# Two cross-attention layers over text and image-prompt tokens, with residuals

A Trainium2 kernel in raw Bass, and a series of changes to it. Each change is traced through the code, then its result is given.

`keys_and_values` forms keys, values and Gram matrices for all batches from fp16 high and low parts, eight batches per chunk and two slots, and stores them in DRAM. `attention` then walks `TURN` on every compute engine, with both layers in flight for neighbouring batches. Each PSUM step has a bank in a ring of `RING = 8`; a bank's `filled` semaphore counts tensor-engine results and its `freed` semaphore counts the reads that release it. The sync engine loads inputs, keys and values, the scalar engine takes exponentials and high parts, and the vector and pool engines take maxima, low parts, clears and residuals. Counted semaphores, computed per batch by `Batch.reached` and `Ring.wait`, order all of them.

## The inputs

The reference program's inputs, by name, type and shape:

~~~text
x: float32 [64, 256, 320]
ctx_2048: float32 [64, 77, 512]
fside_S_0: float32 [256]
L0_xattn_Wq: float32 [320, 320]
L0_xattn_Wk: float32 [320, 512]
L0_xattn_Wv: float32 [320, 512]
L0_xattn_Wk_ip: float32 [320, 512]
L0_xattn_Wv_ip: float32 [320, 512]
L0_xattn_Wo: float32 [320, 320]
L0_xattn_bo: float32 [320]
L1_xattn_W_q: float32 [320, 320]
L1_xattn_W_k: float32 [512, 320]
L1_xattn_W_v: float32 [512, 320]
L1_xattn_W_k_ip: float32 [512, 320]
L1_xattn_W_v_ip: float32 [512, 320]
L1_xattn_W_out: float32 [320, 320]
L1_xattn_b_out: float32 [320]
~~~

## The kernel

This version passes the check below. Parts that the changes do not touch are left out, as marked.

~~~python
from contextlib import ExitStack
import numpy as np
import concourse.bass as bass
from concourse import mybir
F32 = mybir.dt.float32
F16 = mybir.dt.float16
I32 = mybir.dt.int32
ACT = mybir.ActivationFunctionType
ALU = mybir.AluOpType
AX_X = mybir.AxisListType.X
P = 128
B, S, C = 64, 256, 320
E = 512
H = 20
D = C // H
T = 77
IP = 4
TXT = (T, T - IP)
GH = 4
G = H // GH
HALF = GH * D
SC = S // P
EC = E // P
CC = [(0, 128), (128, 128), (256, 64)]
PAIR = 2
NP = H // PAIR
EF = 4
VW = (D + 1, D + 1 + T)
QH = 5
NQ = H // QH
AV = (SC, SC * NQ)
SM = float(D) ** -0.5
EPS = 1e-12
GS = 1.0 / 64
WS = 64.0
RING = 8
MAGIC = 0x5F3759DF
NEWTON = 3
CB = 8
CT = CB * T
HB = CB // 2
HT = HB * T
VT = [(k, min(P, CT - k)) for k in range(0, CT, P)]
KV_USES = ([("k", l, c, half) for l in (0, 1) for c in range(len(CC)) for half in (0, 1)]
           + [("v", l, k, 0) for l in (0, 1) for k in range(len(VT))] + [("g", 1, 0, half) for half in (0, 1)])
KU = len(KV_USES)
KV_STORES = 2 * len(CC) + 2 * 2 + 1
class Batch:
    def __init__(self, i, off=0):
        self.i, self.off = i, off
        self.fixed = isinstance(i, int)
    def at(self, each, k):
        if each == 1:
            return self.i + (self.off + k)
        return self.i * each + (self.off * each + k)
    def index(self):
        return self.i + self.off
    def reached(self, eng, sem, each, k):
        if self.fixed and self.at(each, k) <= 0:
            return
        eng.wait_ge(sem, self.at(each, k))
def merge(a, b):
    out, j = [], 0
# ... lines 64 to 68 left out
    return out + b[j:]
def steps_of(layer, off, text):
    out = []
    for word in text.split():
# ... lines 73 to 82 left out
TURN = turn_steps()
IN_PSUM = ("q", "s", "m", "t", "a", "pt", "ip", "x", "o")
FIRST_ALIKE = 3
class Ring:
    def __init__(self):
        used = [s for s in TURN if s[2] in IN_PSUM]
        self.on = [used[r::RING] for r in range(RING)]
        self.of = {(l, f"{name}{n}"): (k % RING, k // RING, off) for k, (l, off, name, n) in enumerate(used)}
    def bank(self, layer, use):
        return self.of[layer, use][0]
    def order(self, layer, use):
        r, k, off = self.of[layer, use]
        return k - off * len(self.on[r])
    def done(self, r, turn, k):
        def there(t, steps):
            return sum(0 <= t + off < B for _, off, _, _ in steps)
        return sum(there(t, self.on[r]) for t in range(-1, turn)) + there(turn, self.on[r][:k])
    def wait(self, eng, sems, b, layer, use, more):
        r, k, off = self.of[layer, use]
        shift = b.off - off
        if b.fixed:
            if 0 <= b.i + b.off and self.done(r, b.i + shift, k) + more > 0:
                eng.wait_ge(sems[r], self.done(r, b.i + shift, k) + more)
            return
        assert shift in (0, -1)
        each = len(self.on[r])
        eng.wait_ge(sems[r], b.i * each + ((shift - FIRST_ALIKE) * each + self.done(r, FIRST_ALIKE, k) + more))
def inverse_root(eng, done, sq, y, t):
    done(eng.tensor_scalar(y.bitcast(I32), sq.bitcast(I32), 1, None, ALU.logical_shift_right))
    done(eng.tensor_scalar(y.bitcast(I32), y.bitcast(I32), -1.0, float(MAGIC), ALU.mult, ALU.add))
# ... lines 113 to 116 left out
def keys_and_values(nc, psum, ctx, ctxip, wk, wv, wq, wo, wk_ip, wv_ip, k_dram, v_dram, g_dram, vip_dram, wqs, wos,
                    rnorm4):
    both = (0, 1)
    PAIRS = B // CB // 2
    with ExitStack() as stack:
        def sb(name, shape, dt=F32):
            return stack.enter_context(nc.sbuf_tensor(name, shape, dt))
        def sem(name):
            return stack.enter_context(nc.semaphore(name))
# ... lines 126 to 148 left out
        vst = [sb(f"vst{l}", [P, 2, len(VT), 2, C], F16) for l in both]
        gst = sb("gst", [P, 2, CB, 2, T], F16)
        s_raw = {name: sem(f"raw_{name}_loaded") for name in order}
        s_ip = sem("ip_loaded")
        s_zero = sem("tails_cleared")
        s_wh, s_wl = sem("weights_high"), sem("weights_low")
        s_ctx = [sem(f"context_loaded{slot}") for slot in (0, 1)]
        s_ch, s_cl = sem("context_high"), sem("context_low")
        s_filled, s_high, s_freed = sem("kv_filled"), sem("kv_high"), sem("kv_freed")
        s_stored = [sem(f"kv_stored{slot}") for slot in (0, 1)]
        s_ipsq, s_ipf, s_vip, s_chain = sem("ip_squares"), sem("ip_filled"), sem("vip_read"), sem("ip_chain")
        s_last = sem("vip_stored")
        def pairs(eng, chunk):
            for slot in (0, 1):
                chunk(Batch(0), slot)
            with eng.Fori(1, PAIRS) as i:
                for slot in (0, 1):
                    chunk(Batch(i), slot)
        block = stack.enter_context(nc.Block())
        @block.sync
        def _(sp):
            def load_weight(name, src):
                if name[0] in "kv":
                    sp.dma_start(raw[name][:], src.rearrange("(k p) n -> p k n", p=P)).then_inc(s_raw[name], 16)
                else:
                    sp.dma_start(raw[name][:, 0:2, :], src[0:256, :].rearrange("(k p) n -> p k n", p=P))\
                      .then_inc(s_raw[name], 16)
                    sp.dma_start(raw[name][0:64, 2, :], src[256:320, :]).then_inc(s_raw[name], 16)
            def load_context(b, slot):
                src = ctx[:, bass.DynSlice(b.i * (2 * CT) + slot * CT, CT)].rearrange("(k p) n -> p k n", p=P)
                b.reached(sp, s_cl, 2, slot + 1 - 2)
                sp.dma_start(cx[:, slot, :, :], src).then_inc(s_ctx[slot], 16)
            def store(b, slot):
                batch = b.i * (2 * CB) + slot * CB
                token = b.i * (2 * CT) + slot * CT
                b.reached(sp, s_freed, 2 * KU, (slot + 1) * KU)
                for l in both:
                    for c, (c0, m) in reversed(list(enumerate(CC))):
                        dst = k_dram[l][:, c0:c0 + m, bass.DynSlice(token, CT)].rearrange("h c n -> c h n")
                        sp.dma_start(dst, kst[l][0:m, slot, c, :, :]).then_inc(s_stored[slot], 16)
                    full = len(VT) - 1
                    dst = v_dram[l][bass.DynSlice(token, full * P), :].rearrange("(k p) n -> p k n", p=P)
                    sp.dma_start(dst, vst[l][:, slot, 0:full, :, :].rearrange("p k h n -> p k (h n)"))\
                      .then_inc(s_stored[slot], 16)
                    dst = v_dram[l][bass.DynSlice(token + full * P, VT[-1][1]), :]
                    sp.dma_start(dst, vst[l][0:VT[-1][1], slot, full, :, :].rearrange("p h n -> p (h n)"))\
                      .then_inc(s_stored[slot], 16)
                dst = g_dram[bass.DynSlice(batch, CB), :, :].rearrange("b t n -> t b n")
                sp.dma_start(dst, gst[0:TXT[1], slot, :, :, :].rearrange("t b h n -> t b (h n)")).then_inc(s_stored[slot], 16)
            source = {"k0": wk[0], "k1": wk[1], "ki": wk_ip, "v0": wv[0], "v1": wv[1], "q0": wq[0], "q1": wq[1],
                      "o0": wo[0], "o1": wo[1]}
            load_weight("k0", source["k0"])
            load_context(Batch(0), 0)
            for name in order[1:5]:
                load_weight(name, source[name])
            load_context(Batch(0), 1)
            for name in order[5:]:
                load_weight(name, source[name])
            sp.dma_start(wvi[:], wv_ip.rearrange("(k p) n -> p k n", p=P)).then_inc(s_ip, 16)
            sp.dma_start(ctxip_sb[:], ctxip.rearrange("(k p) n -> p k n", p=P)).then_inc(s_ip, 16)
            store(Batch(0), 0)
            store(Batch(0), 1)
            with sp.Fori(1, PAIRS) as i:
                for slot in (0, 1):
                    load_context(Batch(i), slot)
                for slot in (0, 1):
                    store(Batch(i), slot)
            sp.wait_ge(s_vip, 2)
            for k in range(2):
                sp.dma_start(vip_dram[k * P:(k + 1) * P, :], vip[:, k, :]).then_inc(s_last, 16)
            sp.wait_ge(s_last, 32)
            for slot in (0, 1):
                sp.wait_ge(s_stored[slot], 16 * KV_STORES * PAIRS)
        @block.tensor
        def _(pe):
            def three(out, parts):
                for n, (a, b) in enumerate(parts):
                    mm = pe.matmul(out, a, b, start=(n == 0), stop=(n == len(parts) - 1))
                return mm
            def products(wname, c0, m, rhs):
                w = split[wname]
                return [(w[:, hw, k, c0:c0 + m], rhs(hc, k)) for k in range(EC) for hw, hc in ((0, 0), (1, 0), (0, 1))]
            def chunk(b, slot):
                b.reached(pe, s_cl, 2, slot + 1)
                parts = (ch, cl)
                for u, (kind, l, c, half) in enumerate(KV_USES):
                    b.reached(pe, s_freed, 2 * KU, slot * KU + u + 1 - RING)
                    if b.fixed and slot == 0 and kind != "g":
                        pe.wait_ge(s_wl, {"k": (1, 3), "v": (4, 5)}[kind][l])
                    r = u % RING
                    cols = slice(half * HT, (half + 1) * HT)
                    if kind == "k":
                        c0, m = CC[c]
                        o = psum[0:m, r, 0:HT].rearrange("p (b t) -> p b t", t=T)
                        def tokens(t0, t1):
                            def of(h, k):
                                return parts[h][:, slot, k, cols].rearrange("p (b t) -> p b t", t=T)[:, :, t0:t1]
                            return of
                        mm = three(o[:, :, 0:TXT[l]], products(f"k{l}", c0, m, tokens(0, TXT[l])))
                        if l:
                            mm = three(o[:, :, TXT[1]:], products("ki", c0, m, tokens(TXT[1], T)))
                    elif kind == "v":
                        k0, m = VT[c]
                        w = split[f"v{l}"]
                        mm = three(psum[0:m, r, 0:C],
                                   [(parts[hc][:, slot, k, k0:k0 + m], w[:, hw, k, :])
                                    for k in range(EC) for hc, hw in ((0, 0), (0, 1), (1, 0))])
                    else:
                        for j in range(HB):
                            t0 = half * HT + j * T
                            mm = three(psum[0:TXT[1], r, j * T:(j + 1) * T],
                                       [(parts[h1][:, slot, k, t0:t0 + TXT[1]], parts[h2][:, slot, k, t0:t0 + T])
                                        for k in range(EC) for h1, h2 in ((0, 0), (0, 1), (1, 0))])
                    mm.then_inc(s_filled, 1)
            pairs(pe, chunk)
            pe.wait_ge(s_freed, KU * (B // CB))
            pe.wait_ge(s_ipsq, 2)
            pe.wait_ge(s_ip, 32)
            for j in range(2):
                for k in range(EC):
                    mm = pe.matmul(psum[:, j, 0:C], ctxip_sb[:, k, j * P:(j + 1) * P], wvi[:, k, :],
                                   start=(k == 0), stop=(k == EC - 1))
                mm.then_inc(s_ipf, 1)
            for k in range(EC):
                mm = pe.matmul(psum[:, 2, 0:B * IP], ones[:], ipsq[:, k, :], start=(k == 0), stop=(k == EC - 1))
            mm.then_inc(s_ipf, 1)
        def result(kind, l, c, half, slot):
            if kind == "k":
                m = CC[c][1]
                return [kst[l][0:m, slot, c, h, half * HT:(half + 1) * HT] for h in both], m, HT, 1 / WS
            if kind == "v":
                m = VT[c][1]
                return [vst[l][0:m, slot, c, h, :] for h in both], m, C, 1 / WS
            return [gst[0:TXT[1], slot, half * HB:(half + 1) * HB, h, :] for h in both], TXT[1], HT, GS
        def source_of(kind, m, n, u):
            o = psum[0:m, u % RING, 0:n]
            return o.rearrange("p (b t) -> p b t", t=T) if kind == "g" else o
        @block.scalar
        def _(act):
            for n, name in enumerate(order):
                act.wait_ge(s_raw[name], 16 if name[0] in "kv" else 32)
                if name == "q0":
                    act.wait_ge(s_zero, 4)
                t = split[name]
                act.activation(t[:, 0, :, :], raw[name][:], ACT.Copy, scale=WS).then_inc(s_wh, 1)
            def chunk(b, slot):
                b.reached(act, s_stored[slot], 16 * KV_STORES, 0)
                for u, (kind, l, c, half) in enumerate(KV_USES):
                    (high, _), m, n, scale = result(kind, l, c, half, slot)
                    b.reached(act, s_filled, 2 * KU, slot * KU + u + 1)
                    act.activation(high, source_of(kind, m, n, u), ACT.Copy, scale=scale).then_inc(s_high, 1)
            pairs(act, chunk)
            for j in range(2):
                act.wait_ge(s_ipf, j + 1)
                act.activation(vip[:, j, :], psum[:, j, 0:C], ACT.Copy).then_inc(s_vip, 1)
        @block.vector
        def _(dve):
            for n, name in enumerate(order):
                dve.wait_ge(s_wh, n + 1)
                t = split[name]
                dve.scalar_tensor_tensor(t[:, 1, :, :], raw[name][:], WS, t[:, 0, :, :], ALU.mult, ALU.subtract)\
                   .then_inc(s_wl, 1)
            dve.memset(ones[:], 1.0).then_inc(s_ipsq, 1)
            def chunk(b, slot):
                for u, (kind, l, c, half) in enumerate(KV_USES):
                    (high, low), m, n, scale = result(kind, l, c, half, slot)
                    b.reached(dve, s_high, 2 * KU, slot * KU + u + 1)
                    dve.scalar_tensor_tensor(low, source_of(kind, m, n, u), scale, high, ALU.mult, ALU.subtract)\
                       .then_inc(s_freed, 1)
            pairs(dve, chunk)
            dve.wait_ge(s_ip, 32)
            dve.tensor_tensor(ipsq[:], ctxip_sb[:], ctxip_sb[:], ALU.mult).then_inc(s_ipsq, 1)
            count = [0]
            def done(ins):
                count[0] += 1
                ins.then_inc(s_chain, 1)
                dve.wait_ge(s_chain, count[0])
            dve.wait_ge(s_ipf, 3)
            done(dve.tensor_scalar(ipss[:], psum[:, 2, 0:B * IP], EPS * EPS, None, ALU.max))
            inverse_root(dve, done, ipss[:], ipy[:], ipt[:])
            done(dve.tensor_scalar(rnorm4[:].rearrange("p b n -> p (b n)"), ipy[:], 4.0, None, ALU.mult))
        @block.gpsimd
        def _(pool):
            for l in both:
                for name in (f"q{l}", f"o{l}"):
                    pool.memset(raw[name][64:P, 2, :], 0.0).then_inc(s_zero, 1)
            pool.wait_ge(s_zero, 4)
            pool.memset(one[:], 1.0).then_inc(s_zero, 1)
            pool.wait_ge(s_zero, 5)
            def chunk(b, slot):
                b.reached(pool, s_ctx[slot], 16, 16)
                b.reached(pool, s_filled, 2 * KU, (slot - 1) * KU)
                pool.tensor_tensor(ch[:, slot, :, :], cx[:, slot, :, :],
                                   one[:].unsqueeze(2).to_broadcast([P, EC, CT]), ALU.mult).then_inc(s_ch, 1)
                b.reached(pool, s_ch, 2, slot + 1)
                pool.tensor_tensor(cl[:, slot, :, :], cx[:, slot, :, :], ch[:, slot, :, :], ALU.subtract)\
                    .then_inc(s_cl, 1)
            pairs(pool, chunk)
def attention(nc, psum, x, mask, bias, ident_d, ipmask_d, ind_d, k_dram, v_dram, g_dram, vip_dram, wqs, wos, rnorm4,
              out):
    both = (0, 1)
    with ExitStack() as stack:
        def sb(name, shape, dt=F32):
            return stack.enter_context(nc.sbuf_tensor(name, shape, dt))
        def sem(name):
            return stack.enter_context(nc.semaphore(name))
# ... lines 355 to 395 left out
        def pair(name):
            return [sem(f"{name}{l}") for l in both]
# ... lines 398 to 419 left out
        SEMD = 14 + 3 * NEWTON
        KB_LOADS = 2 * GH
        def bank(l, use):
            return psum[:, ring.bank(l, use), :]
        def previous(b):
            return Batch(b.i, b.off - 1)
        def wait_fill(eng, l, b, use, before=False):
            ring.wait(eng, filled, previous(b) if before else b, l, use, 1)
        def wait_free(eng, l, b, use, reads=()):
            latest = {ring.bank(l, use): (ring.order(l, use), use, 0)}
            for other in reads:
                r, k = ring.bank(l, other), ring.order(l, other) + 1
                if r not in latest or latest[r][0] < k:
                    latest[r] = (k, other, 1)
            for _, other, more in latest.values():
                ring.wait(eng, freed, b, l, other, more)
        def fill_sem(l, use):
            return filled[ring.bank(l, use)]
        def wait_read(eng, l, b, use, before=False):
            ring.wait(eng, freed, previous(b) if before else b, l, use, 1)
        def free_sem(l, use):
            return freed[ring.bank(l, use)]
        def low_parts(eng, l, b, p):
            n = TXT[l]
            wait_read(eng, l, b, f"t{p}")
            eng.tensor_tensor(el[l][0:n, p * PAIR:(p + 1) * PAIR, :],
                              ef[l][0:n, p % EF, :].rearrange("t (h s) -> t h s", s=S),
                              eh[l][0:n, p * PAIR:(p + 1) * PAIR, :], ALU.subtract).then_inc(s_el[p % 2][l], 1)
        def turns(eng, turn):
            for i in range(-1, FIRST_ALIKE):
                turn(i)
            with eng.Fori(FIRST_ALIKE, B - 1) as i:
                turn(i)
            for i in range(B - 1, B + 2):
                turn(i)
        def program(eng, steps):
            def turn(i):
                for layer, off, name, n in TURN:
                    if name in steps and (not isinstance(i, int) or 0 <= i + off < B):
                        steps[name](layer, Batch(i, off), n)
            turns(eng, turn)
        dve_clears = [kb[0], kb[1], mneg[0], vh[0], vl[0], eh[0], el[0], vh[1], vl[1], mneg[1]]
        pool_clears = [xin[0], xin[1], at[0], at[1], eh[1], el[1]]
        DVE_CLEARS = len(dve_clears) + 3
        POOL_CLEARS = len(pool_clears) + 1
        WEIGHTS = 9
        block = stack.enter_context(nc.Block())
        @block.sync
        def _(sp):
# ... lines 469 to 477 left out
            def load_x(b):
                b.reached(sp, s_xl[0], 1, 0)
                b.reached(sp, s_res[0], 3, 0)
                src = x[bass.DynSlice(b.index(), 1), :, :].rearrange("a c s -> (a c) s")
                sp.dma_start(xin[0][:, 0:2, :], src[0:256, :].rearrange("(k p) s -> p k s", p=P)).then_inc(s_x, 16)
                sp.dma_start(xin[0][0:64, 2, :], src[256:320, :]).then_inc(s_x, 16)
            def load_keys(l, b):
                src = k_dram[l].rearrange("h (g j d) n -> j d (h g) n", g=G, j=GH)
                tokens = bass.DynSlice(b.index() * T, T)
                wait_fill(sp, l, b, f"t{NP - 1}", before=True)
                for j in reversed(range(GH)):
                    for r, parts in ((0, 2), (1, 1)):
                        p0 = r * HALF + j * D
                        dst = kb[l][p0:p0 + D, j, 0:parts, :, :].rearrange("p h g t -> p (h g) t")
                        sp.dma_start(dst, src[j, :, 0:parts * G, tokens]).then_inc(s_kb[l], 16)
            def load_values(l, b):
                src = v_dram[l][bass.DynSlice(b.index() * T, T), :]
                b.reached(sp, s_v[l], 2, 0)
                sp.dma_start(vst[l][:].rearrange("t h n -> t (h n)"), src).then_inc(s_vst[l], 16)
            def load_gram(b):
                b.reached(sp, s_gr, 2, 0)
                src = g_dram[bass.DynSlice(b.index(), 1), :, :].rearrange("b t n -> (b t) n")
                sp.dma_start(gst[0:TXT[1], :, :].rearrange("t h n -> t (h n)"), src).then_inc(s_gst, 16)
            def load_vip(b):
                b.reached(sp, s_vb, 1, 0)
                src = vip_dram[bass.DynSlice(b.index() * IP, IP), :]
                sp.dma_start(viprow[:], src.unsqueeze(0).to_broadcast([H, IP, C])).then_inc(s_viprow, 16)
            def store(b):
                wait_read(sp, 1, b, "o2")
                dst = out[bass.DynSlice(b.index(), 1), :, :].rearrange("a c s -> (a c) s")
                sp.dma_start(dst[0:256, :].rearrange("(k p) s -> p k s", p=P), outt[:, 0:2, :]).then_inc(s_store, 16)
                sp.dma_start(dst[256:320, :], outt[0:64, 2, :]).then_inc(s_store, 16)
            sp.wait_ge(s_zero_dve, 2)
            sp.wait_ge(s_zero_pool, 1)
            for l in both:
                sp.dma_start(kb[l][HALF:P, :, 1, :, :], ind_d.rearrange("p (j g t) -> p j g t", j=GH, g=G))\
                  .then_inc(s_ind, 16)
            def turn(i):
                def there(off):
                    return not isinstance(i, int) or 0 <= i + off < B
                if there(-1):
# ... lines 519 to 533 left out
        def _(pe):
            pe.wait_ge(s_w, 16 * WEIGHTS)
            pe.wait_ge(s_ind, 32)
            pe.wait_ge(s_zero_dve, DVE_CLEARS)
            pe.wait_ge(s_zero_pool, POOL_CLEARS)
            def project_split(o, w, c0, m, xparts):
                parts = [(w[0:kk, hw, k, c0:c0 + m], xparts[0:kk, hx, k, :])
                         for k, (_, kk) in enumerate(CC) for hw, hx in ((0, 0), (1, 0), (0, 1))]
                for n, (a, b) in enumerate(parts):
                    mm = pe.matmul(o, a, b, start=(n == 0), stop=(n == len(parts) - 1))
                return mm
            def query(l, b, c):
                c0, m = CC[c]
                wait_free(pe, l, b, f"q{c}")
                b.reached(pe, s_xl[l], 1, 1)
                project_split(bank(l, f"q{c}")[0:m, 0:S], wqs[l], c0, m, xs[l]).then_inc(fill_sem(l, f"q{c}"), 1)
            def scores(l, b, n):
                s, g = divmod(n, G)
                use = f"s{n}"
                wait_free(pe, l, b, use, [f"q{g // 2}"])
                b.reached(pe, s_kb[l], 16 * KB_LOADS, 16 * KB_LOADS)
                o = bank(l, use)[:, 0:GH * T].rearrange("p (h t) -> p h t", t=T)
                q = qs[l][:, g, s * P:(s + 1) * P]
                mm = pe.matmul(o, q, kb[l][:, :, 0, g, :], start=True, stop=(l == 0))
                if l:
                    mm = pe.matmul(o, q[0:HALF, :], kb[l][0:HALF, :, 1, g, :], start=False, stop=True)
                mm.then_inc(fill_sem(l, use), 1)
            def turn_max(l, b, n):
                wait_free(pe, l, b, "m0", [] if l else [f"s{k}" for k in range(SC * G)])
                if l:
                    b.reached(pe, s_mr, SC * G, SC * G)
                o = bank(l, "m0").bitcast(F16)
                for s in range(SC):
                    mm = pe.transpose(o[:, s * P:(s + 1) * P], mneg[l][:, s, :], ident16[:])
                mm.then_inc(fill_sem(l, "m0"), 1)
            def turned_scores(l, b, p):
                use = f"t{p}"
                wait_free(pe, l, b, use, ["m0"])
                b.reached(pe, s_qm[l], 1, 1)
                if p * PAIR >= GH:
                    b.reached(pe, s_ms[l], 1, 1)
                for j in range(PAIR):
                    g, hj = divmod(p * PAIR + j, GH)
                    o = bank(l, use)[0:TXT[l], j * S:(j + 1) * S]
                    pe.matmul(o, kb[l][:, hj, 0, g, 0:TXT[l]], qs[l][:, g, :], start=True, stop=False)
                    mm = pe.matmul(o, kb[l][:, hj, 1, g, 0:TXT[l]], qm[l][:, g, :], start=False, stop=True)
                mm.then_inc(fill_sem(l, use), 1)
            def attend(l, b, n):
                use = f"a{n}"
                s, q = divmod(n, NQ) if l else (n, 0)
                heads = range(q * QH, (q + 1) * QH) if l else range(H)
                wait_free(pe, l, b, use, [f"t{p}" for p in range(heads[0] // PAIR, heads[-1] // PAIR + 1)])
                for odd in (0, 1):
                    b.reached(pe, s_el[odd][l], NP // 2, (heads[-1] // PAIR + 2 - odd) // 2)
                b.reached(pe, s_v[l], 2, 2)
                if l:
                    b.reached(pe, s_gr, 2, 2)
                w = VW[l]
# ... lines 592 to 598 left out
            def turn_probs(l, b, n):
                wait_free(pe, l, b, "pt0")
                b.reached(pe, s_pip, 1, 1)
                for s in range(SC):
                    mm = pe.transpose(bank(l, "pt0")[0:H * IP, s * P:(s + 1) * P],
                                      pip[:, s, :, :].rearrange("p h n -> p (h n)"), ident[:])
                mm.then_inc(fill_sem(l, "pt0"), 1)
            def attend_ip(l, b, s):
                use = f"ip{s}"
                wait_free(pe, l, b, use, ["pt0"])
                b.reached(pe, s_vb, 1, 1)
                pe.matmul(bank(l, use)[:, 0:C], pt[:, s * P:(s + 1) * P], vbip[:],
                          start=True, stop=True).then_inc(fill_sem(l, use), 1)
            def turn_attended(l, b, c):
                wait_free(pe, l, b, f"x{c}", [f"{'ip' if l else 'a'}{s}" for s in range(SC)])
                for s in range(SC):
                    mm = pe.transpose(bank(l, f"x{c}")[:, s * P:(s + 1) * P], at[l][:, s, c * P:(c + 1) * P], ident[:])
                mm.then_inc(fill_sem(l, f"x{c}"), 1)
            def project(l, b, c):
                c0, m = CC[c]
                wait_free(pe, l, b, f"o{c}", [f"x{k}" for k in range(3)])
                project_split(bank(l, f"o{c}")[0:m, 0:S], wos[l], c0, m, att[l]).then_inc(fill_sem(l, f"o{c}"), 1)
            program(pe, {"q": query, "s": scores, "m": turn_max, "t": turned_scores, "a": attend, "pt": turn_probs,
                         "ip": attend_ip, "x": turn_attended, "o": project})
        @block.scalar
        def _(act):
            act.wait_ge(s_zero_dve, DVE_CLEARS)
            act.wait_ge(s_zero_pool, POOL_CLEARS)
            def query(l, b, c):
                wait_fill(act, l, b, f"q{c}")
                wait_fill(act, l, b, f"t{NP - 1}", before=True)
                for j in range(CC[c][1] // HALF):
                    act.activation(qs[l][0:HALF, 2 * c + j, :], bank(l, f"q{c}")[j * HALF:(j + 1) * HALF, 0:S],
                                   ACT.Copy, scale=SM / WS).then_inc(s_qh[l], 1)
            def scores(l, b, n):
                if l == 0:
                    return
                s, g = divmod(n, G)
                b.reached(act, s_mx, SC * G, n + 1)
                wait_read(act, 1, b, f"a{AV[1] - 1}", before=True)
                b.reached(act, s_semd, SEMD, 0)
                o = bank(l, f"s{n}")[:, 0:GH * T].rearrange("p (h t) -> p h t", t=T)
                act.activation(sip[:, s, g * GH:(g + 1) * GH, :], o[:, :, TXT[1]:T], ACT.Copy).then_inc(s_sip, 1)
                for j in range(GH):
                    h = g * GH + j
                    ins = act.activation(est[:, s, h, :], o[:, j, 0:TXT[1]], ACT.Exp, bias=nm[:, s, h:h + 1])
                ins.then_inc(free_sem(l, f"s{n}"), 1)
            def turn_max(l, b, n):
                wait_fill(act, l, b, "m0")
                wait_fill(act, l, b, f"t{NP - 1}", before=True)
                act.activation(qm[l][HALF:P, 0, :], bank(l, "m0").bitcast(F16)[HALF:P, 0:S], ACT.Copy)\
                   .then_inc(free_sem(l, "m0"), 1)
            def turned_scores(l, b, p):
                use = f"t{p}"
                wait_fill(act, l, b, use)
                b.reached(act, s_el[p % 2][l], NP // 2, p // 2 + 1 - EF // 2)
                n = TXT[l]
                act.activation(ef[l][0:n, p % EF, :], bank(l, use)[0:n, :], ACT.Exp)
                wait_fill(act, l, b, f"a{AV[l] - 1}", before=True)
                act.activation(eh[l][0:n, p * PAIR:(p + 1) * PAIR, :],
                               bank(l, use)[0:n, :].rearrange("t (h s) -> t h s", s=S), ACT.Exp)\
                   .then_inc(free_sem(l, use), 1)
            def attend(l, b, n):
                if l == 0:
                    return
                s, q = divmod(n, NQ)
                wait_fill(act, l, b, f"a{n}")
                b.reached(act, s_at0, 1, 0)
                o = bank(l, f"a{n}")[:, 0:QH * VW[1]].rearrange("p (h w) -> p h w", w=VW[1])
                act.activation(ust[:, s, q * QH:(q + 1) * QH, :], o[:, :, 0:D + 1], ACT.Copy)
                act.activation(ast[:, s, q * QH:(q + 1) * QH, :], o[:, :, D + 1 + TXT[1]:], ACT.Copy).then_inc(s_ast, 1)
            def fused_exp(l, b, n):
                if n != NEWTON + 2:
                    return
                b.reached(act, s_semd, SEMD, SEMD - 3)
                act.activation(fu[:], fu[:], ACT.Exp).then_inc(s_fe, 1)
            def turn_probs(l, b, n):
                wait_fill(act, l, b, "pt0")
                act.activation(pt[:], bank(l, "pt0")[0:H * IP, 0:S], ACT.Copy).then_inc(free_sem(l, "pt0"), 1)
            def turn_attended(l, b, c):
                m = CC[c][1]
                wait_fill(act, l, b, f"x{c}")
                act.activation(att[l][0:m, 0, c, :], bank(l, f"x{c}")[0:m, 0:S], ACT.Copy).then_inc(s_ath[l], 1)
            program(act, {"q": query, "s": scores, "m": turn_max, "t": turned_scores, "a": attend, "sem": fused_exp,
                          "pt": turn_probs, "x": turn_attended})
        @block.vector
        def _(dve):
            for t in dve_clears:
                dve.memset(t[:], 0.0).then_inc(s_zero_dve, 1)
            dve.wait_ge(s_zero_dve, len(dve_clears))
            for l in both:
                dve.memset(vh[l][0:TXT[l], :, D:D + 1], 1.0).then_inc(s_zero_dve, 1)
            dve.wait_ge(s_w, 16 * WEIGHTS)
            dve.tensor_copy(ident16[:], ident[:]).then_inc(s_zero_dve, 1)
            dve.wait_ge(s_zero_dve, DVE_CLEARS)
            dve.wait_ge(s_zero_pool, POOL_CLEARS)
            def split_input(l, b, n):
                if l == 0:
                    b.reached(dve, s_x, 32, 32)
                else:
                    for c in range(3):
                        wait_read(dve, 0, b, f"o{c}")
                wait_fill(dve, l, b, "q2", before=True)
                dve.tensor_copy(xs[l][:, 0, :, :], xin[l][:]).then_inc(s_xh[l], 1)
            def gram(l, b, n):
                b.reached(dve, s_gst, 16, 16)
                wait_fill(dve, l, b, f"a{AV[l] - 1}", before=True)
                for h, t in enumerate((vh[1], vl[1])):
                    dve.tensor_copy(t[0:TXT[1], :, D + 1:],
                                    gst[0:TXT[1], h, :].unsqueeze(1).to_broadcast([TXT[1], H, T])).then_inc(s_gr, 1)
            def query(l, b, c):
                groups = CC[c][1] // HALF
# ... lines 711 to 716 left out
                if c == 2:
                    wait_fill(dve, l, b, f"t{NP - 1}", before=True)
                    dve.tensor_copy(qm[l][0:HALF, :, :], qs[l][0:HALF, :, :]).then_inc(s_qm[l], 1)
            def scores(l, b, n):
                s, g = divmod(n, G)
                wait_fill(dve, l, b, f"s{n}")
                wait_fill(dve, l, b, "m0", before=True)
                o = bank(l, f"s{n}")[:, 0:GH * T].rearrange("p (h t) -> p h t", t=T)[:, :, 0:TXT[l]]
                m = mneg[l][:, s, HALF + g * GH:HALF + (g + 1) * GH]
                dve.tensor_reduce(m, o, AX_X, ALU.max, negate=True).then_inc(s_mr if l else free_sem(l, f"s{n}"), 1)
                if l:
                    wait_read(dve, l, b, f"s{n}", before=True)
                    b.reached(dve, s_mr, SC * G, n + 1)
                    dve.tensor_copy(nm[:, s, g * GH:(g + 1) * GH], m).then_inc(s_mx, 1)
            def turn_max(l, b, n):
                wait_read(dve, l, b, "m0")
                dve.tensor_copy(qm[l][HALF:P, 1:, :], qm[l][HALF:P, 0:1, :].to_broadcast([HALF, G - 1, S]))\
                   .then_inc(s_ms[l], 1)
            def turned_scores(l, b, p):
                if p % 2 == 0:
                    low_parts(dve, l, b, p)
            def attend(l, b, n):
                if l == 0:
                    wait_fill(dve, l, b, f"a{n}")
                    o = bank(l, f"a{n}")[:, 0:H * VW[0]].rearrange("p (h w) -> p h w", w=VW[0])
                    wait_read(dve, l, b, f"a{n}", before=True)
                    dve.reciprocal(rd[0][:, n, :], o[:, :, D]).then_inc(s_rd[0], 1)
                    b.reached(dve, s_rd[0], SC, n + 1)
                    wait_fill(dve, l, b, "x2", before=True)
                    dve.tensor_tensor(at[0][:, n, 0:C].rearrange("p (h d) -> p h d", d=D), o[:, :, 0:D],
                                      rd[0][:, n, :].unsqueeze(2).to_broadcast([P, H, D]), ALU.mult)\
# ... lines 748 to 757 left out
            def semantic(l, b, n):
                def after(k):
                    b.reached(dve, s_semd, SEMD, k)
# ... lines 761 to 803 left out
                else:
                    wait_fill(dve, l, b, "x2", before=True)
                    b.reached(dve, s_rd[1], 1, 1)
                    dve.tensor_tensor(at[1][:, :, 0:C].rearrange("p s (h d) -> p s h d", d=D), ust[:, :, :, 0:D],
# ... lines 808 to 814 left out
                    dve.tensor_tensor(fm[:], fm[:], mask_sb[:].unsqueeze(2).to_broadcast([P, SC, H]), ALU.mult)\
                       .then_inc(s_semd, 1)
                    wait_fill(dve, l, b, "pt0", before=True)
                    after(SEMD)
                    dve.tensor_tensor(pip[:].rearrange("p s h n -> p (s h) n"), fuv, fmb, ALU.mult).then_inc(s_pip, 1)
            def attend_ip(l, b, s):
                wait_fill(dve, l, b, f"ip{s}")
                b.reached(dve, s_at0, 1, 1)
                dve.tensor_tensor(at[1][:, s, 0:C], bank(l, f"ip{s}")[:, 0:C], at[1][:, s, 0:C], ALU.add)\
                   .then_inc(free_sem(l, f"ip{s}"), 1)
            def turn_attended(l, b, c):
                m = CC[c][1]
                b.reached(dve, s_ath[l], 3, c + 1)
                dve.tensor_tensor(att[l][0:m, 1, c, :], bank(l, f"x{c}")[0:m, 0:S], att[l][0:m, 0, c, :], ALU.subtract)\
                   .then_inc(free_sem(l, f"x{c}"), 1)
            def project(l, b, c):
                m = CC[c][1]
                wait_fill(dve, l, b, f"o{c}")
                b.reached(dve, s_res[l], 3, 3)
                o = bank(l, f"o{c}")[0:m, 0:S]
                if l == 0:
                    previous(b).reached(dve, s_xl[1], 1, 1)
                    previous(b).reached(dve, s_res[1], 3, 3)
                    dst = xin[1][0:m, c, :]
                else:
                    b.reached(dve, s_store, 32, 0)
                    dst = outt[0:m, c, :]
                dve.scalar_tensor_tensor(dst, o, 1 / WS, res[l][0:m, c, :], ALU.mult, ALU.add)\
                   .then_inc(free_sem(l, f"o{c}"), 1)
# ... lines 844 to 846 left out
        def _(pool):
            for t in pool_clears:
                pool.memset(t[:], 0.0).then_inc(s_zero_pool, 1)
            pool.memset(one[:], 1.0).then_inc(s_zero_pool, 1)
            pool.wait_ge(s_w, 16 * WEIGHTS)
            pool.wait_ge(s_zero_pool, POOL_CLEARS)
            pool.wait_ge(s_zero_dve, DVE_CLEARS)
            def split_input(l, b, n):
                b.reached(pool, s_xh[l], 1, 1)
                pool.tensor_tensor(xs[l][:, 1, :, :], xin[l][:], xs[l][:, 0, :, :], ALU.subtract).then_inc(s_xl[l], 1)
            def values(l, b, n):
                b.reached(pool, s_vst[l], 16, 16)
                wait_fill(pool, l, b, f"a{AV[l] - 1}", before=True)
                m = TXT[l]
                for h, t in enumerate((vh[l], vl[l])):
                    pool.tensor_tensor(t[0:m, :, 0:D], vst[l][0:m, h, :].rearrange("t (h d) -> t h d", d=D),
                                       one[0:m, :].unsqueeze(2).to_broadcast([m, H, D]), ALU.mult).then_inc(s_v[l], 1)
            def residual(l, b, c):
                m = CC[c][1]
                if l == 0:
                    b.reached(pool, s_x, 32, 32)
                else:
                    wait_read(pool, 0, b, f"o{c}")
                wait_read(pool, l, b, f"o{c}", before=True)
                pool.tensor_tensor(res[l][0:m, c, :], xin[l][0:m, c, :], bias_sb[l][0:m, c:c + 1].to_broadcast([m, S]),
                                   ALU.add).then_inc(s_res[l], 1)
            def ip_values(l, b, n):
                b.reached(pool, s_viprow, 16, 16)
                wait_fill(pool, l, b, "ip1", before=True)
                pool.tensor_tensor(vbip[:].rearrange("k (h d) -> k h d", d=D),
                                   viprow[:].rearrange("k (h d) -> k h d", d=D),
                                   ipmask[:].unsqueeze(2).to_broadcast([H * IP, H, D]), ALU.mult).then_inc(s_vb, 1)
            def turned_scores(l, b, p):
                if p % 2:
                    low_parts(pool, l, b, p)
            program(pool, {"xs": split_input, "v": values, "res": residual, "g": ip_values, "t": turned_scores})
def attention_stack_kernel(nc, x, ctx, ctxip, mask, wq, wk, wv, wo, bias, wk_ip, wv_ip, ident_d, ipmask_d, ind_d, out):
    both = (0, 1)
    k_dram = [nc.dram_tensor(f"k_dram{l}", (2, C, B * T), F16, kind="Internal").ap() for l in both]
    v_dram = [nc.dram_tensor(f"v_dram{l}", (B * T, 2 * C), F16, kind="Internal").ap() for l in both]
    g_dram = nc.dram_tensor("g_dram", (B, TXT[1], 2 * T), F16, kind="Internal").ap()
    vip_dram = nc.dram_tensor("vip_dram", (B * IP, C), F32, kind="Internal").ap()
    with ExitStack() as stack:
        def sb(name, shape, dt=F32):
            return stack.enter_context(nc.sbuf_tensor(name, shape, dt))
        psum = stack.enter_context(nc.psum_tensor("psum", [P, RING, 512], F32))
# ... lines 893 to 899 left out
_OUT = (B, C, S)
def kernel(x, ctx_2048, fside_S_0, L0_xattn_Wq, L0_xattn_Wk, L0_xattn_Wv, L0_xattn_Wk_ip, L0_xattn_Wv_ip, L0_xattn_Wo,
# ... lines 902 to 905 left out
    def turned(a):
        return np.ascontiguousarray(np.swapaxes(np.asarray(a), -1, -2))
# ... lines 908 to 926 left out
    ap = {n: nc.dram_tensor(f"in_{n}", a.shape, mybir.dt.from_np(a.dtype), kind="ExternalInput").ap()
          for n, a in arrays.items()}
    out = nc.dram_tensor("out", _OUT, F32, kind="ExternalOutput").ap()
# ... lines 930 to 936 left out
~~~

## The check

Each version is built for the chip and then run in the instruction-level simulator with its race detector on. The run must end, and the outputs must be finite and agree with the reference within bounds. A version can fail by a data race (a PSUM bank conflict among them), a semaphore race, a deadlock, NaN or inf, wrong values, a read of memory that it has not written, or a refusal by the build. The simulator fills memory that was never written with NaN and refuses most reads of bytes that still belong to an earlier tile.

## Change 1, to the kernel above

~~~diff
--- before.py
+++ after.py
@@ -550,7 +550,8 @@
             def scores(l, b, n):
                 s, g = divmod(n, G)
                 use = f"s{n}"
-                wait_free(pe, l, b, use, [f"q{g // 2}"])
+                wait_free(pe, l, b, use)
+                wait_read(pe, l, b, f"q{g // 2}")
                 b.reached(pe, s_kb[l], 16 * KB_LOADS, 16 * KB_LOADS)
                 o = bank(l, use)[:, 0:GH * T].rearrange("p (h t) -> p h t", t=T)
                 q = qs[l][:, g, s * P:(s + 1) * P]
@@ -559,16 +560,20 @@
                     mm = pe.matmul(o, q[0:HALF, :], kb[l][0:HALF, :, 1, g, :], start=False, stop=True)
                 mm.then_inc(fill_sem(l, use), 1)
             def turn_max(l, b, n):
-                wait_free(pe, l, b, "m0", [] if l else [f"s{k}" for k in range(SC * G)])
+                wait_free(pe, l, b, "m0")
                 if l:
                     b.reached(pe, s_mr, SC * G, SC * G)
+                else:
+                    for k in range(SC * G - RING, SC * G):
+                        wait_read(pe, l, b, f"s{k}")
                 o = bank(l, "m0").bitcast(F16)
                 for s in range(SC):
                     mm = pe.transpose(o[:, s * P:(s + 1) * P], mneg[l][:, s, :], ident16[:])
                 mm.then_inc(fill_sem(l, "m0"), 1)
             def turned_scores(l, b, p):
                 use = f"t{p}"
-                wait_free(pe, l, b, use, ["m0"])
+                wait_free(pe, l, b, use)
+                wait_read(pe, l, b, "m0")
                 b.reached(pe, s_qm[l], 1, 1)
                 if p * PAIR >= GH:
                     b.reached(pe, s_ms[l], 1, 1)
@@ -605,12 +610,18 @@
                 mm.then_inc(fill_sem(l, "pt0"), 1)
             def attend_ip(l, b, s):
                 use = f"ip{s}"
-                wait_free(pe, l, b, use, ["pt0"])
+                wait_free(pe, l, b, use)
+                wait_read(pe, l, b, "pt0")
                 b.reached(pe, s_vb, 1, 1)
                 pe.matmul(bank(l, use)[:, 0:C], pt[:, s * P:(s + 1) * P], vbip[:],
                           start=True, stop=True).then_inc(fill_sem(l, use), 1)
             def turn_attended(l, b, c):
-                wait_free(pe, l, b, f"x{c}", [f"{'ip' if l else 'a'}{s}" for s in range(SC)])
+                wait_free(pe, l, b, f"x{c}")
+                if l:
+                    wait_read(pe, l, b, f"ip{SC - 1}")
+                else:
+                    for s in range(SC):
+                        wait_read(pe, l, b, f"a{s}")
                 for s in range(SC):
                     mm = pe.transpose(bank(l, f"x{c}")[:, s * P:(s + 1) * P], at[l][:, s, c * P:(c + 1) * P], ident[:])
                 mm.then_inc(fill_sem(l, f"x{c}"), 1)
~~~

The change gives `scores`, `turn_max`, `turned_scores`, `attend_ip` and `turn_attended` separate `wait_read` calls in place of `reads` lists, naming fewer uses in two of them. Two things are to be checked: whether the waits on `s2` to `s9` in `turn_max` cover all of `mneg[0]`, and whether the single wait on `ip1` in `turn_attended` covers both halves of `at[1]`.

`scores` on the vector engine fills `mneg[0]` in ten steps: `s, g = divmod(n, G)` gives each step four of columns 64 to 83 in one half. Each reduce increments its own use's free semaphore. The new loop waits for n = 2 to 9. The `n + 1` counts in that function require rising `n` in layer 1; with layer 0's steps in the same order, the reduces of `s0` and `s1` stand ahead of eight more on a strict FIFO queue. The columns outside 64 to 83 hold the memset that the tensor engine awaits through `DVE_CLEARS`.

For `at[1]`, `attend_ip` adds bank `ip{s}` into `at[1][:, s, 0:C]` after waiting on `s_at0`, once per half, and frees `ip0` and `ip1`. `ip1` is the later use: `ip_values` overwrites `vbip` after waiting for the previous batch's `ip1` alone. A free of `ip1` means the s = 1 add has completed; the s = 0 add precedes it on the same FIFO. Both halves are covered, and layer 0 still waits for `a0` and `a1`.

Verdict: it passes the check.

Result: the version passed the check.

## Change 2, on top of change 1

~~~diff
--- before.py
+++ after.py
@@ -90,9 +90,6 @@
         self.of = {(l, f"{name}{n}"): (k % RING, k // RING, off) for k, (l, off, name, n) in enumerate(used)}
     def bank(self, layer, use):
         return self.of[layer, use][0]
-    def order(self, layer, use):
-        r, k, off = self.of[layer, use]
-        return k - off * len(self.on[r])
     def done(self, r, turn, k):
         def there(t, steps):
             return sum(0 <= t + off < B for _, off, _, _ in steps)
@@ -425,14 +422,8 @@
             return Batch(b.i, b.off - 1)
         def wait_fill(eng, l, b, use, before=False):
             ring.wait(eng, filled, previous(b) if before else b, l, use, 1)
-        def wait_free(eng, l, b, use, reads=()):
-            latest = {ring.bank(l, use): (ring.order(l, use), use, 0)}
-            for other in reads:
-                r, k = ring.bank(l, other), ring.order(l, other) + 1
-                if r not in latest or latest[r][0] < k:
-                    latest[r] = (k, other, 1)
-            for _, other, more in latest.values():
-                ring.wait(eng, freed, b, l, other, more)
+        def wait_free(eng, l, b, use):
+            ring.wait(eng, freed, b, l, use, 0)
         def fill_sem(l, use):
             return filled[ring.bank(l, use)]
         def wait_read(eng, l, b, use, before=False):
@@ -587,7 +578,9 @@
                 use = f"a{n}"
                 s, q = divmod(n, NQ) if l else (n, 0)
                 heads = range(q * QH, (q + 1) * QH) if l else range(H)
-                wait_free(pe, l, b, use, [f"t{p}" for p in range(heads[0] // PAIR, heads[-1] // PAIR + 1)])
+                wait_free(pe, l, b, use)
+                for p in range(heads[0] // PAIR, heads[-1] // PAIR + 1):
+                    wait_read(pe, l, b, f"t{p}")
                 for odd in (0, 1):
                     b.reached(pe, s_el[odd][l], NP // 2, (heads[-1] // PAIR + 2 - odd) // 2)
                 b.reached(pe, s_v[l], 2, 2)
@@ -627,7 +620,9 @@
                 mm.then_inc(fill_sem(l, f"x{c}"), 1)
             def project(l, b, c):
                 c0, m = CC[c]
-                wait_free(pe, l, b, f"o{c}", [f"x{k}" for k in range(3)])
+                wait_free(pe, l, b, f"o{c}")
+                for k in range(3):
+                    wait_read(pe, l, b, f"x{k}")
                 project_split(bank(l, f"o{c}")[0:m, 0:S], wos[l], c0, m, att[l]).then_inc(fill_sem(l, f"o{c}"), 1)
             program(pe, {"q": query, "s": scores, "m": turn_max, "t": turned_scores, "a": attend, "pt": turn_probs,
                          "ip": attend_ip, "x": turn_attended, "o": project})
~~~

The change removes `Ring.order` and the `reads` argument of `wait_free`, and gives `attend` and `project` one `wait_read` per earlier use. Two things are to be checked: whether no remaining caller needs `order` or passes `reads`, and whether `attend` and `project` still wait for their bank's last reader and for every `t{p}` or `x{k}` whose results they consume.

The tensor engine's `program` has nine steps: `query`, `scores`, `turn_max`, `turned_scores`, `attend`, `turn_probs`, `attend_ip`, `turn_attended` and `project`. In the version it starts from, only `attend` and `project` still pass a list, and this change rewrites both. `order` served the comparison inside `wait_free`, which goes with it. All nine calls now fit `wait_free(eng, l, b, use)`.

`ring.wait(eng, freed, b, l, use, 0)` asks for `done(r, turn, k)`, the frees of every earlier use of that bank, so each step still awaits its bank's last reader. In layer 0 `attend` takes heads 0 to 19 and waits for `t0` to `t9`. In layer 1 five heads per step give `t0` to `t2`, `t2` to `t4`, `t5` to `t7` and `t7` to `t9`. Each of those frees sits on the activation that writes `eh`; `el` has its own counts on `s_el`.

`project` waits for `x0`, `x1` and `x2`, freed by the vector subtraction into `att[l][0:m, 1, c, :]`. That subtraction first waits for `s_ath`, so both parts of all three chunks are written.

Verdict: it passes the check.

Result: the version passed the check.

## Change 3, on top of change 2

~~~diff
--- before.py
+++ after.py
@@ -473,17 +473,16 @@
                 sp.dma_start(xin[0][:, 0:2, :], src[0:256, :].rearrange("(k p) s -> p k s", p=P)).then_inc(s_x, 16)
                 sp.dma_start(xin[0][0:64, 2, :], src[256:320, :]).then_inc(s_x, 16)
             def load_keys(l, b):
+                wait_fill(sp, l, b, f"t{NP - 1}", before=True)
                 src = k_dram[l].rearrange("h (g j d) n -> j d (h g) n", g=G, j=GH)
-                tokens = bass.DynSlice(b.index() * T, T)
-                wait_fill(sp, l, b, f"t{NP - 1}", before=True)
-                for j in reversed(range(GH)):
+                for j in range(GH):
                     for r, parts in ((0, 2), (1, 1)):
                         p0 = r * HALF + j * D
                         dst = kb[l][p0:p0 + D, j, 0:parts, :, :].rearrange("p h g t -> p (h g) t")
-                        sp.dma_start(dst, src[j, :, 0:parts * G, tokens]).then_inc(s_kb[l], 16)
+                        sp.dma_start(dst, src[j, :, 0:parts * G, bass.DynSlice(b.index() * T, T)]).then_inc(s_kb[l], 16)
             def load_values(l, b):
+                b.reached(sp, s_v[l], 2, 0)
                 src = v_dram[l][bass.DynSlice(b.index() * T, T), :]
-                b.reached(sp, s_v[l], 2, 0)
                 sp.dma_start(vst[l][:].rearrange("t h n -> t (h n)"), src).then_inc(s_vst[l], 16)
             def load_gram(b):
                 b.reached(sp, s_gr, 2, 0)
~~~

The change makes `load_keys` issue its DMAs in ascending `j` with the `DynSlice` built anew for each, and moves the waits of `load_keys` and `load_values` ahead of their source expressions. Two things are to be checked: whether each rebuilt `b.index() * T` builds and gives the same token offset, and whether every write of `kb[l]` still follows the last `t{NP - 1}` matmuls of the previous batch.

`Batch.index` returns `self.i + self.off`, and `load_keys` leaves both alone. Each of the GH × 2 = 8 DMAs now builds `bass.DynSlice(b.index() * T, T)`, the form `load_values` already uses, from the same loop index and the same T = 77. All eight slices start at token 77 times the batch, and the last ends at 64 × 77 = `B * T`. The offset is unchanged.

`wait_fill(sp, l, b, f"t{NP - 1}", before=True)` is now the first line, ahead of every DMA; the rearrange below it moves no data. It waits for the fill of `t9` of the previous batch, attached to that step's last matmul. Matmuls complete in program order, so the earlier reads of `kb[l]` are over too.

Ascending `j` changes no byte: `p0 = r * HALF + j * D` gives each DMA its own sixteen rows, in column block `j`. The tensor engine waits for all eight through 16 × 8 = 128 on `s_kb`. `load_values` still waits on `s_v[l]` before its DMA.

Verdict: it passes the check.

Result: the version passed the check.

## Change 4, to the kernel above

~~~diff
--- before.py
+++ after.py
@@ -559,16 +559,20 @@
                     mm = pe.matmul(o, q[0:HALF, :], kb[l][0:HALF, :, 1, g, :], start=False, stop=True)
                 mm.then_inc(fill_sem(l, use), 1)
             def turn_max(l, b, n):
-                wait_free(pe, l, b, "m0", [] if l else [f"s{k}" for k in range(SC * G)])
+                wait_free(pe, l, b, "m0")
                 if l:
                     b.reached(pe, s_mr, SC * G, SC * G)
+                else:
+                    for k in range(SC * G - RING, SC * G):
+                        wait_read(pe, l, b, f"s{k}")
                 o = bank(l, "m0").bitcast(F16)
                 for s in range(SC):
                     mm = pe.transpose(o[:, s * P:(s + 1) * P], mneg[l][:, s, :], ident16[:])
                 mm.then_inc(fill_sem(l, "m0"), 1)
             def turned_scores(l, b, p):
                 use = f"t{p}"
-                wait_free(pe, l, b, use, ["m0"])
+                wait_free(pe, l, b, use)
+                wait_read(pe, l, b, "m0")
                 b.reached(pe, s_qm[l], 1, 1)
                 if p * PAIR >= GH:
                     b.reached(pe, s_ms[l], 1, 1)
~~~

The change replaces the `reads` lists of `turn_max` and `turned_scores` with separate `wait_read` calls, naming only the last `RING` score uses for layer 0. Two things are to be checked: whether `turned_scores` still waits both for its own bank and for the reader of `m0`, and whether the waits on `s2` to `s9` cover every column of `mneg[0]` that `turn_max` transposes.

`turned_scores` now calls `wait_free(pe, l, b, use)`, whose dictionary holds one entry, the use's own bank with 0 more: every earlier use there must be freed. `wait_read(pe, l, b, "m0")` then asks for one count past the uses before `m0` in its bank. That count is incremented by the scalar engine's activation from `m0` into `qm[l][HALF:P, 0, :]`. With shared or separate banks, both conditions are waited for in full.

Layer 0's `mneg[0]` is written by ten reduces, four columns each: n = 0 to 4 fill half 0 and n = 5 to 9 fill half 1, columns 64 to 83. Each increments `free_sem(l, f"s{n}")`, and `range(SC * G - RING, SC * G)` waits for n = 2 to 9. The `n + 1` counts of `scores` require rising `n` in layer 1, and layer 0's steps are taken in the same order. The vector queue is strict FIFO, and eight reduces follow `s1` before the last count. The remaining columns hold start-up zeros, awaited through `DVE_CLEARS`. Every transposed column is written.

Verdict: it passes the check.

Result: the version passed the check.

## Change 5, on top of change 2

~~~diff
--- before.py
+++ after.py
@@ -149,10 +149,10 @@
         s_ip = sem("ip_loaded")
         s_zero = sem("tails_cleared")
         s_wh, s_wl = sem("weights_high"), sem("weights_low")
-        s_ctx = [sem(f"context_loaded{slot}") for slot in (0, 1)]
+        s_ctx = sem("context_loaded")
         s_ch, s_cl = sem("context_high"), sem("context_low")
         s_filled, s_high, s_freed = sem("kv_filled"), sem("kv_high"), sem("kv_freed")
-        s_stored = [sem(f"kv_stored{slot}") for slot in (0, 1)]
+        s_stored = sem("kv_stored")
         s_ipsq, s_ipf, s_vip, s_chain = sem("ip_squares"), sem("ip_filled"), sem("vip_read"), sem("ip_chain")
         s_last = sem("vip_stored")
         def pairs(eng, chunk):
@@ -174,7 +174,7 @@
             def load_context(b, slot):
                 src = ctx[:, bass.DynSlice(b.i * (2 * CT) + slot * CT, CT)].rearrange("(k p) n -> p k n", p=P)
                 b.reached(sp, s_cl, 2, slot + 1 - 2)
-                sp.dma_start(cx[:, slot, :, :], src).then_inc(s_ctx[slot], 16)
+                sp.dma_start(cx[:, slot, :, :], src).then_inc(s_ctx, 16)
             def store(b, slot):
                 batch = b.i * (2 * CB) + slot * CB
                 token = b.i * (2 * CT) + slot * CT
@@ -182,16 +182,16 @@
                 for l in both:
                     for c, (c0, m) in reversed(list(enumerate(CC))):
                         dst = k_dram[l][:, c0:c0 + m, bass.DynSlice(token, CT)].rearrange("h c n -> c h n")
-                        sp.dma_start(dst, kst[l][0:m, slot, c, :, :]).then_inc(s_stored[slot], 16)
+                        sp.dma_start(dst, kst[l][0:m, slot, c, :, :]).then_inc(s_stored, 16)
                     full = len(VT) - 1
                     dst = v_dram[l][bass.DynSlice(token, full * P), :].rearrange("(k p) n -> p k n", p=P)
                     sp.dma_start(dst, vst[l][:, slot, 0:full, :, :].rearrange("p k h n -> p k (h n)"))\
-                      .then_inc(s_stored[slot], 16)
+                      .then_inc(s_stored, 16)
                     dst = v_dram[l][bass.DynSlice(token + full * P, VT[-1][1]), :]
                     sp.dma_start(dst, vst[l][0:VT[-1][1], slot, full, :, :].rearrange("p h n -> p (h n)"))\
-                      .then_inc(s_stored[slot], 16)
+                      .then_inc(s_stored, 16)
                 dst = g_dram[bass.DynSlice(batch, CB), :, :].rearrange("b t n -> t b n")
-                sp.dma_start(dst, gst[0:TXT[1], slot, :, :, :].rearrange("t b h n -> t b (h n)")).then_inc(s_stored[slot], 16)
+                sp.dma_start(dst, gst[0:TXT[1], slot, :, :, :].rearrange("t b h n -> t b (h n)")).then_inc(s_stored, 16)
             source = {"k0": wk[0], "k1": wk[1], "ki": wk_ip, "v0": wv[0], "v1": wv[1], "q0": wq[0], "q1": wq[1],
                       "o0": wo[0], "o1": wo[1]}
             load_weight("k0", source["k0"])
@@ -214,8 +214,7 @@
             for k in range(2):
                 sp.dma_start(vip_dram[k * P:(k + 1) * P, :], vip[:, k, :]).then_inc(s_last, 16)
             sp.wait_ge(s_last, 32)
-            for slot in (0, 1):
-                sp.wait_ge(s_stored[slot], 16 * KV_STORES * PAIRS)
+            sp.wait_ge(s_stored, 16 * KV_STORES * (B // CB))
         @block.tensor
         def _(pe):
             def three(out, parts):
@@ -289,7 +288,7 @@
                 t = split[name]
                 act.activation(t[:, 0, :, :], raw[name][:], ACT.Copy, scale=WS).then_inc(s_wh, 1)
             def chunk(b, slot):
-                b.reached(act, s_stored[slot], 16 * KV_STORES, 0)
+                b.reached(act, s_stored, 2 * 16 * KV_STORES, (slot - 1) * 16 * KV_STORES)
                 for u, (kind, l, c, half) in enumerate(KV_USES):
                     (high, _), m, n, scale = result(kind, l, c, half, slot)
                     b.reached(act, s_filled, 2 * KU, slot * KU + u + 1)
@@ -333,7 +332,7 @@
             pool.memset(one[:], 1.0).then_inc(s_zero, 1)
             pool.wait_ge(s_zero, 5)
             def chunk(b, slot):
-                b.reached(pool, s_ctx[slot], 16, 16)
+                b.reached(pool, s_ctx, 2 * 16, (slot + 1) * 16)
                 b.reached(pool, s_filled, 2 * KU, (slot - 1) * KU)
                 pool.tensor_tensor(ch[:, slot, :, :], cx[:, slot, :, :],
                                    one[:].unsqueeze(2).to_broadcast([P, EC, CT]), ALU.mult).then_inc(s_ch, 1)
@@ -499,7 +498,6 @@
                 sp.dma_start(dst[0:256, :].rearrange("(k p) s -> p k s", p=P), outt[:, 0:2, :]).then_inc(s_store, 16)
                 sp.dma_start(dst[256:320, :], outt[0:64, 2, :]).then_inc(s_store, 16)
             sp.wait_ge(s_zero_dve, 2)
-            sp.wait_ge(s_zero_pool, 1)
             for l in both:
                 sp.dma_start(kb[l][HALF:P, :, 1, :, :], ind_d.rearrange("p (j g t) -> p j g t", j=GH, g=G))\
                   .then_inc(s_ind, 16)
~~~

The change merges the per-slot semaphores `s_ctx` and `s_stored` into one each, rescales their waits, and drops the sync engine's wait on `s_zero_pool`. Two things are to be checked: whether each count waited for on `s_ctx` and `s_stored` can be reached only when that slot's own DMAs have landed, and whether the pool's clear of `xin[0]` is ordered before the DMAs of `load_x`.

`load_context(Batch(0), 0)` and `load_context(Batch(0), 1)` each add 16 to `s_ctx`. Their calls on `s_cl` compute -1 and 0, so `reached` returns both times, and only four `load_weight` calls, which issue DMAs without waiting, lie between. Pool's first `chunk` waits for 16. The Trainium skill's page "DMA: Bandwidth & Descriptors" states that the 16 arrives as separate increments from engines that finish independently, and that with two DMAs in flight the later one's can fill the earlier one's count. Reaching 16 does not show that slot 0 landed, so the multiply can read `cx[:, 0, :, :]` stale. `s_stored` shares the flaw from pair 1: slot 0 waits for 352 - 176 = 176 while slot 1's eleven stores feed the same count.

The dropped `sp.wait_ge(s_zero_pool, 1)` is a second fault: batch 0's `load_x` skips both its own waits, leaving pool's memset of `xin[0]` unordered against its DMAs. That lies in `attention`, which comes after `keys_and_values` on every engine, so the context wait is met first.

Verdict: it fails with a semaphore race.

Result: the version failed with a semaphore race.

~~~text
SemaphoreRace: Pool (I-2856) waits for semaphore $113 context_loaded >= 16, which can be met by SP (I-53) (incremented it to 16) and also by SP (I-58) (incremented it to 32): on hardware the wait may pass after either.
~~~

## Change 6, on top of change 4

~~~diff
--- before.py
+++ after.py
@@ -571,8 +571,7 @@
                 mm.then_inc(fill_sem(l, "m0"), 1)
             def turned_scores(l, b, p):
                 use = f"t{p}"
-                wait_free(pe, l, b, use)
-                wait_read(pe, l, b, "m0")
+                wait_free(pe, l, b, use, ["m0"])
                 b.reached(pe, s_qm[l], 1, 1)
                 if p * PAIR >= GH:
                     b.reached(pe, s_ms[l], 1, 1)
~~~

The change returns `turned_scores` to one `wait_free` call with `["m0"]` in its `reads` list, leaving `turn_max` with separate waits. Two things are to be checked: whether `wait_free` keeps the later of the two counts by `ring.order` wherever `m0` and `t{p}` share a bank, and whether the scalar engine's read of `m0` into `qm[l]` is complete before the matmuls use `qm[l]`.

`wait_free` starts `latest` with the bank of `t{p}`, holding `ring.order(l, use)` and 0 more, then tests `m0` with `ring.order(l, "m0") + 1`. `order` is `k - off * len(self.on[r])`, the use's place in its bank's sequence for one batch. `t{p}` consumes `m0`, so in a shared bank its place is at least one higher, `latest[r][0] < k` is false, and the own entry stays. Its count is the frees of all earlier uses of that bank, `m0` among them. In separate banks the dictionary holds two entries and both are waited for.

The free of `m0` is `.then_inc(free_sem(l, "m0"), 1)` on the activation that writes `qm[l][HALF:P, 0, :]`, so it arrives when that write is complete. Steps p = 0 and 1 use heads 0 to 3, group 0 alone. From p = 2, where `p * PAIR >= GH`, the tensor engine also waits for `s_ms`, the vector copy into groups 1 to 4. Rows 0 to 63 are covered by `s_qm`. Every row of `qm[l]` is written before the matmuls read it.

Verdict: it passes the check.

Result: the version passed the check.
